# A change to a kernel

A Trainium2 kernel in raw Bass. Each change is traced through the code before it is run; then its result is given, and at the end why.

## The inputs

From the reference program:

~~~python
kernel_name = 'mk_gnn_preln_d1_gnn_r16_673c24'
~~~

The reference program's inputs, by name, type and shape:

~~~text
x: float32 [1024, 512]
src: int32 [16384]
dst: int32 [16384]
L0_gnn_cond: float32 [16, 256, 512]
L0_gnn_bn_w: float32 [512]
L0_gnn_bn_b: float32 [512]
L0_gnn_gcn_in_w: float32 [512, 512]
L0_gnn_gcn_in_b: float32 [512]
L0_gnn_gcn_out_w: float32 [512, 512]
L0_gnn_gcn_out_b: float32 [512]
L0_gnn_Wq: float32 [4, 512, 512]
L0_gnn_Wk: float32 [4, 512, 512]
L0_gnn_Wv: float32 [4, 512, 512]
L0_gnn_Wo: float32 [4, 512, 512]
L0_gnn_ln2_w: float32 [4, 512]
L0_gnn_ln2_b: float32 [4, 512]
L0_gnn_ln3_w: float32 [4, 512]
L0_gnn_ln3_b: float32 [4, 512]
L0_gnn_geglu_w: float32 [4, 512, 4096]
L0_gnn_geglu_b: float32 [4, 4096]
L0_gnn_ffo_w: float32 [4, 2048, 512]
L0_gnn_ffo_b: float32 [4, 512]
~~~

## The kernel

This version passes the check below. Parts that the changes do not touch are left out, as marked.

~~~python
import concourse.bass as bass
from concourse import mybir
from contextlib import ExitStack
def gnn_preln_kernel(
    nc: bass.Bass,
    x: bass.AP,
    src: bass.AP,
    dst: bass.AP,
    condT: bass.AP,
    pieces: bass.AP,
    cols: bass.AP,
    rows: bass.AP,
    out: bass.AP,
):
# ... lines 15 to 22 left out
    P = 128
    N, D = x.shape
    NT, KC = N // P, D // P
    GROUPS = condT.shape[0]
    M = condT.shape[3] // 2
    PAIRS = 4
    E = src.shape[0] * src.shape[1]
    CHUNKS = E // P
    HALF = N // 2
    L = (pieces.shape[0] - 10) // 32
    UNITS = GROUPS * PAIRS
    MG = 8
    PIECES = 4 * MG
    FIRST_PIECES = 10
# ... lines 37 to 49 left out
    with ExitStack() as ctx:
# ... lines 51 to 54 left out
        stage = sb("stage", [P, 2, 1024], f32)
        oT_hi = sb("oT_hi", [P, PAIRS, P], f32r)
        oT_lo = sb("oT_lo", [P, PAIRS, P], f32r)
        o_full = sb("o_full", [P, PAIRS, P], f32)
        full = sb("full", [P, 2, D], f32)
        bias_row = sb("bias_row", [P, D], f32)
        cols_sb = sb("cols_sb", [P, cols.shape[1]], f32)
        ident = sb("ident", [P, P], f32)
        mhalf = sb("mhalf", [P, NT], f32)
        stats = sb("stats", [P, 2, 6], f32)
        mv = sb("mv", [P, 2], f32)
        veps = sb("veps", [P, 1], f32)
        rstd = sb("rstd", [P, 1], f32)
# ... lines 68 to 95 left out
        (h,), (oh_s, oh_d, iota0, iota1, shift, minus, before, ones16, ind, ge, per_col, need_row), (_, raw0) = overlay(
            [("h", [P, NT, D], f32)],
            [("oh_s", [P, RING, P], f16), ("oh_d", [P, RING, HALF], f16), ("iota0", [P, SLOTS + 1], f16),
             ("iota1", [P, HALF], f16), ("shift", [P, HALF], f16), ("minus", [P, P], f16),
             ("before", [P, P], f16), ("ones16", [P, P], f16), ("ind", [P, NT, P], f16),
             ("ge", [P, SLOTS], f16), ("per_col", [P, NT], f16), ("need_row", [P, P], f16)],
# ... lines 102 to 112 left out
        cond_hi, cond_lo, xT3_hi, xT3_lo = cond[0::2], cond[1::2], xT3[0::2], xT3[1::2]
# ... lines 114 to 127 left out
        (d_low, d_high), (xs_hi,), (at16b,), (pe_, pn, q_sb, z2, xT2_hi, xT2_lo), (f0_hi, f0_lo) = overlay(
            [("d_low", [P, CHUNKS, 32], f16), ("d_high", [P, CHUNKS, 32], f16)],
            [("xs_hi", [P, NT, D], f32r)],
            [("at16b", [P, NT, N], i16)],
            [("p_exp", [P, 2, M], f32), ("p_norm", [P, 2, M], f32), ("q_sb", [P, D], f32),
             ("z2", [P, D], f32), ("xT2_hi", [P, KC, P], f32r), ("xT2_lo", [P, KC, P], f32r)],
# ... lines 134 to 147 left out
        pos_in = dig_h[:, 0:2, :].rearrange("p a (c n) -> p (a c) n", n=P)
        strip = ind[:, :, :].rearrange("p b n -> p (b n)")[:, 0:HALF + 3 * P]
        one_of = [ind[:, 3, :], ind[:, 7, :]]
        upto = dig_l[:, 0, :].bitcast(f16).rearrange("p (b n) -> p b n", n=P)
        d5_i = dig_l[:, 1, 0:2 * CHUNKS].bitcast(i32).rearrange("p (a n) -> p a n", a=2)
        blk_i = dig_l[:, 2, 0:CHUNKS].bitcast(i32)
        def xs_of(use, t):
            return xs_2[:, t, :] if use else (xs_a, xs_b)[t // (NT // 2)][:, t % (NT // 2), :]
        ps = ctx.enter_context(nc.psum_tensor("ps", [P, 8, 512], f32))
        sums = ps[:, :, :].rearrange("p a n -> p (a n)")
        K_BANK, V_BANK, S_BANK, T_BANK, PV_BANK, X_BANK, Y_BANK = 0, 1, 2, 3, 4, 6, 7
        at_s = nc.dram_tensor("at_s", [P, NT * N], i16, kind="Internal").ap()
        res_s = nc.dram_tensor("res_s", [N, D], f32, kind="Internal").ap()
        x_in = [sem("x_in0"), sem("x_in1")]
        cols_in, ends_in, row_in = sem("cols_in"), sem("ends_in"), sem("row_in")
        stage_in = [sem("stage_in0"), sem("stage_in1")]
        raw_in = sem("raw_in")
        res_out = [sem("res_out0"), sem("res_out1")]
        res_in = [sem("res_in0"), sem("res_in1")]
        at_out, at_in, out_done = sem("at_out"), sem("at_in"), sem("out_done")
        waited = sem("waited")
# ... lines 169 to 177 left out
        rs = sem("rs")
# ... lines 179 to 181 left out
        c_hi, c_lo = sem("c_hi"), sem("c_lo")
# ... lines 183 to 187 left out
        g_mm, xs_ok, xs_hi_ok, xs_lo_ok, agg_mm, gcn_ok = (
            sem("g_mm"), sem("xs_ok"), sem("xs_hi_ok"), sem("xs_lo_ok"), sem("agg_mm"), sem("gcn_ok"))
        hT_mm = sem("hT_mm")
        w_hi_ok, w_ok = sem("w_hi_ok"), sem("w_ok")
        k_mm, k_hi_ok, k_ok = sem("k_mm"), sem("k_hi_ok"), sem("k_ok")
        v_mm, v_hi_ok, v_ok = sem("v_mm"), sem("v_hi_ok"), sem("v_ok")
# ... lines 194 to 196 left out
        z2_ok, t2_mm, full2_ok, x2_hi_ok, x2_ok = (sem("z2_ok"), sem("t2_mm"), sem("full2_ok"),
                                                   sem("x2_hi_ok"), sem("x2_ok"))
        q_mm, q_ok, qt_mm, qb_hi_ok, qb_ok, qb_zero = (sem("q_mm"), sem("q_ok"), sem("qt_mm"),
                                                       sem("qb_hi_ok"), sem("qb_ok"), sem("qb_zero"))
        o_part_ok = sem("o_part_ok")
        o_hi_ok, o_ok, wo_mm, h_att, z3_ok, h_bias = (sem("o_hi_ok"), sem("o_ok"), sem("wo_mm"),
                                                      sem("h_att"), sem("z3_ok"), sem("h_bias"))
        t3_mm, full3_ok, x3_hi_ok, x3_ok = sem("t3_mm"), sem("full3_ok"), sem("x3_hi_ok"), sem("x3_ok")
        u_mm, gel_ok, ff_ok, f_hi_ok, f_ok, ffo_mm, h_ffo = (
            sem("u_mm"), sem("gel_ok"), sem("ff_ok"), sem("f_hi_ok"), sem("f_ok"), sem("ffo_mm"),
            sem("h_ffo"))
        block = ctx.enter_context(nc.Block())
        def wait_apart(eng, on, value):
            eng.wait_ge(on, value)
            eng.sem_inc(waited, 1)
        def bits(ap):
            return ap.bitcast(f32)
# ... lines 214 to 218 left out
        def up_place(part, a, r):
            return (wg_hi, wg_lo)[part][:, a, 2 * r:2 * r + 2].rearrange("p k v n -> p (k v n)")
# ... lines 221 to 227 left out
        def _(sp):
            sp.dma_start(ends_i[:, 0, :], src).then_inc(ends_in, 16)
            sp.dma_start(ends_i[:, 1, :], dst).then_inc(ends_in, 16)
            for half in range(2):
                r = slice(half * NT // 2, (half + 1) * NT // 2)
                sp.dma_start(x1[:, r, :], x.rearrange("(t p) d -> p t d", p=P)[:, r, :]).then_inc(x_in[half], 16)
            sp.dma_start(cols_sb[:, :], cols).then_inc(cols_in, 16)
            sp.dma_start(bias_row[:, :], rows[0:1, :].partition_broadcast(P)).then_inc(row_in, 16)
            def piece(n, slot, first=False):
                if not first:
                    sp.wait_ge(w_ok, n - 1)
                sp.dma_start(stage[:, slot, :], pieces[n]).then_inc(stage_in[slot], 16)
            piece(0, 0, True)
            piece(1, 1, True)
            for half in range(2):
                r = slice(half * NT // 2, (half + 1) * NT // 2)
                sp.wait_ge(x1_ok, (half + 1) * NT // 2)
# ... lines 245 to 250 left out
            sp.wait_ge(oh_used, CHUNKS + FLUSH * FLUSHES)
            sp.dma_start(raw0[:, :, :].rearrange("p a n -> p (a n)"), condT[0].rearrange("p k n -> p (k n)"))\
              .then_inc(raw_in, 16)
            for n in range(6, 8):
                piece(n, n % 2)
            sp.wait_ge(a_dec, NT)
            sp.dma_start(at_s, at16[:, :, :].rearrange("p t n -> p (t n)")).then_inc(at_out, 16)
            for n in range(8, FIRST_PIECES):
                piece(n, n % 2)
            sp.wait_ge(w_ok, FIRST_PIECES)
# ... lines 261 to 270 stand in the diff
                with sp.Fori(0, MG // 2) as j:
                    for a in range(2):
                        for r in range(4):
                            n = FIRST_PIECES + PIECES * l + 8 * j + 4 * a + r
                            sp.wait_ge(w_ok, n - 1)
                            sp.dma_start(stage[:, r % 2, :], pieces[n]).then_inc(stage_in[r % 2], 16)
                sp.wait_ge(h_bias, GROUPS * l + GROUPS)
# ... lines 278 to 283 stand in the diff
            for half, buf in enumerate((w_hi, w_lo)):
                r = slice(half * NT // 2, (half + 1) * NT // 2)
                sp.dma_start(bits(buf[:, 3]), res_s.rearrange("(t p) d -> p t d", p=P)[:, r, :])\
                  .then_inc(res_in[half], 16)
            for t in range(NT):
                sp.wait_ge(res_ok, t + 1)
                sp.dma_start(out[t * P:(t + 1) * P, :], h[:, t, :]).then_inc(out_done, 16)
# ... lines 291 to 297 stand in the diff
            pool.sem_inc(f_ok, 2)
            pool.sem_inc(x3_ok, 2)
            pool.memset(ident[:, :], 0.0).then_inc(const_ok, 1)
# ... lines 301 to 313 left out
            def rsqrt(k):
                wait_apart(pool, ln, 2 * k + 2)
                pool.tensor_scalar(veps[:, :], mv[:, 1:2], EPS, None, ALU.add).then_inc(rs, 1)
                pool.wait_ge(rs, 2 * k + 1)
                pool.tensor_tensor(rstd[:, :], veps[:, :], mhalf[:, 0:1], ALU.pow).then_inc(rs, 1)
            def w_low(n, slot, hi, lo):
                pool.wait_ge(w_hi_ok, n + 1)
                pool.tensor_tensor(lo, stage[:, slot, :], bits(hi), ALU.subtract).then_inc(w_ok, 1)
            def d_apart(which, out):
                pool.tensor_tensor(out[:, :, :], d5[:, which, :].unsqueeze(2).broadcast_to([P, CHUNKS, 32]),
                                   iota0[:, 0:32].unsqueeze(1).broadcast_to([P, CHUNKS, 32]),
                                   ALU.subtract).then_inc(d_apart_ok, 1)
# ... lines 326 to 330 left out
            pool.tensor_scalar(x_veps[:, :], x_mv[:, :, 1], EPS, None, ALU.add).then_inc(x_rs, 1)
# ... lines 332 to 334 left out
            pool.tensor_tensor(x_nm[:, :], x_mv[:, :, 0], x_rstd[:, :], ALU.mult).then_inc(x_rs, 1)
            pool.wait_ge(x_rs, 3)
            pool.tensor_scalar(x_nm[:, :], x_nm[:, :], -1.0, None, ALU.mult).then_inc(x_rs, 1)
            pool.wait_ge(b_ln, 2 * KC)
            pool.tensor_scalar(x_veps[:, 0:KC], x_mv[:, 0:KC, 1], EPS, None, ALU.add).then_inc(b_rs, 1)
# ... lines 340 to 343 left out
            def zero_q():
                pool.memset(bits(qbd_hi[:, :, :, :]), 0.0).then_inc(qb_zero, 1)
                pool.memset(bits(qbd_lo[:, :, :, :]), 0.0).then_inc(qb_zero, 1)
            def xs_split(use, step):
                for t in range(0, NT, step):
                    pool.wait_ge(xs_hi_ok, NT * use + t + 1)
                    pool.tensor_tensor(xs_lo[:, t, :], xs_of(use, t), bits(xs_hi[:, t, :]), ALU.subtract)\
# ... lines 351 to 356 stand in the diff
                    pool.wait_ge(x2_hi_ok, GROUPS * l + g + 1)
# ... lines 358 to 365 stand in the diff
                    rsqrt(norm0 + 2 * g)
                    rsqrt(norm0 + 2 * g + 1)
                    x2_low(g + 1)
# ... lines 369 to 377 stand in the diff
                    pool.tensor_tensor(f_lo[a][:, c, half * HALF:(half + 1) * HALF], ff[:, s % 2, :],
                                       bits(f_hi[a][:, c, half * HALF:(half + 1) * HALF]),
                                       ALU.subtract).then_inc(f_ok, 1)
                def weights_low(j, a, s):
                    w_low(FIRST_PIECES + PIECES * l + 8 * j + 4 * a + 2 + s, s % 2,
# ... lines 383 to 386 left out
                    f_low(j, a, s)
                def mlp_group(j, a, last=False):
                    for s in range(4):
# ... lines 390 to 404 stand in the diff
                mlp_step(0, 0, 3)
                mlp_group(0, 1)
                with pool.Fori(1, MG // 2 - 1) as j:
                    mlp_group(j, 0)
                    mlp_group(j, 1)
                mlp_group(MG // 2 - 1, 0)
# ... lines 411 to 416 stand in the diff
                                   full[:, t % 2, :].rearrange("p (k n) -> p k n", n=P),
                                   bits(yT_hi[:, :, t * P:(t + 1) * P]), ALU.subtract).then_inc(y_lo, 1)
            xs_split(1, 2)
        @block.scalar
        def _(act):
            def w_high(n, slot, place):
                wait_apart(act, stage_in[slot], 8 * n + (16 if slot == 0 else 8))
                act.activation(place, stage[:, slot, :], ACT.Copy).then_inc(w_hi_ok, 1)
# ... lines 425 to 443 left out
            def d_square(place, n, apart):
                act.wait_ge(d_apart_ok, apart)
                act.activation(place, place, ACT.Square).then_inc(d_sq_ok, 1)
            def d_equal(place, n):
                act.wait_ge(d_sq_ok, n)
                act.activation(place, place, ACT.Relu, bias=1.0, scale=-1.0).then_inc(d_oh_ok, 1)
# ... lines 450 to 470 left out
            def xs_high(use, t):
                act.wait_ge(xs_ok, NT * use + t + 1)
                act.activation(xs_hi[:, t, :], xs_of(use, t), ACT.Copy).then_inc(xs_hi_ok, 1)
# ... lines 474 to 510 left out
            def a_digits(f):
                place = [counts[:, t, HALF:N] if f == 0 else dig_h[:, t, :] for t in range(NT)]
                def fix(t):
                    act.wait_ge(a_round, NT * f + t + 1)
                    act.activation(place[t], place[t], ACT.Copy, bias=-ROUND).then_inc(a_digit, 1)
                def cut_at(t):
                    if f == 2:
                        act.wait_ge(a_acc, 2 * t + 2)
                    act.activation(place[t], ps[:, t, :], ACT.Copy, bias=ROUND, scale=1 / DIGIT).then_inc(a_round, 1)
# ... lines 520 to 542 left out
            for n in range(4, FIRST_PIECES):
                w_high(n, n % 2, attn_place(0, (n - 2) // 2, n % 2))
            act.wait_ge(agg_half, 1)
            act.wait_ge(raw_in, 16)
# ... lines 547 to 552 stand in the diff
                def v_high(u, mc, slot, bank=V_BANK):
                    act.wait_ge(v_mm, u + 1)
                    act.activation(v_hi[:, slot, mc, :], ps[:, bank, :], ACT.Copy).then_inc(v_hi_ok, 1)
                def k_high(u):
                    act.wait_ge(k_mm, u + 1)
                    act.activation(kT_hi[:, :], ps[:, K_BANK, :], ACT.Copy).then_inc(k_hi_ok, 1)
                def x2_high(g):
                    act.wait_ge(full2_ok, g + 1)
                    act.activation(xT2_hi[:, :, :].rearrange("p k n -> p (k n)"), full[:, 0, :], ACT.Copy)\
                        .then_inc(x2_hi_ok, 1)
                def q_copy(g):
                    act.wait_ge(q_mm, g + 1)
                    act.activation(q_sb[:, :], ps[:, Y_BANK, :], ACT.Copy, scale=Q_SCALE).then_inc(q_ok, 1)
                def q_high(g):
                    act.wait_ge(qt_mm, g + 1)
                    for e in range(2):
                        r = slice(64 * e, 64 * e + 64)
                        last = act.activation(
                            qbd_hi[r, :, :, r],
                            ps[r, X_BANK, :].rearrange("d (p b n) -> d p b n", p=PAIRS, b=2), ACT.Copy)
                    last.then_inc(qb_hi_ok, 1)
                def o_high(g):
                    act.wait_ge(o_part_ok, 2 + PAIRS * g + PAIRS)
                    act.activation(oT_hi[:, :, :], o_full[:, :, :], ACT.Copy).then_inc(o_hi_ok, 1)
                def x3_high(t):
                    act.wait_ge(t3_mm, NT * l + t + 1)
                    wait_apart(act, x3_ok, NT * l + t + 1)
# ... lines 580 to 586 left out
                    act.activation(xT3_hi[t // 4][:, :, t % 4 * P:(t % 4 + 1) * P],
                                   full[:, t % 2, :].rearrange("p (k n) -> p k n", n=P), ACT.Copy)\
                        .then_inc(x3_hi_ok, 1)
                def unit(u, g, p, par, last=False, first=False, opens_last=False):
                    act.wait_ge(mx_ok, u + 1)
                    for b in range(2):
                        e = act.activation(pe_[:, b, :], ps[:, S_BANK, b * M:(b + 1) * M], ACT.Exp,
                                           bias=nmx[:, b:b + 1], accum_out=rsum[:, b:b + 1])
                    e.then_inc(exp_ok, 1)
                    if not (last and p == 3):
                        k_high(u + 1)
                    if opens_last:
                        x3_high(0)
                    if p == 2 and last:
                        x3_high(3)
                    if p == 3 and last:
                        x3_high(4)
                    if p == 3 and not last:
# ... lines 605 to 611 stand in the diff
                    if p == 1 and last:
                        for r in range(2):
                            w_high(FIRST_PIECES + PIECES * l + r, r, up_place(0, 0, r))
                    act.wait_ge(t_mm, u + 1)
                    act.activation(pT[:, :, 0, :], ps[:, T_BANK, :].rearrange("p (c n) -> p c n", n=P),
                                   ACT.Copy)\
                        .then_inc(pT_hi_ok, 1)
                    if p == 1 and not last:
                        x2_high(g + 1)
                    if p == 2 and not last:
                        q_copy(g + 1)
                    if p == 1 and last:
                        x3_high(2)
                    if p == 3 and last:
                        x3_high(5)
                def body(g, par, last=False, ahead=True):
                    u, gg = UNITS * l + PAIRS * g, GROUPS * l + g
                    for p in range(1, 4):
                        unit(u + p, gg, p, par, last)
                        if ahead and p == 2:
                            raw_here(g + 2)
                            cond_high(g + 2, par, 0, stage)
                        if ahead and p == 3:
# ... lines 635 to 653 stand in the diff
                body(GROUPS - 2, 0, ahead=False)
                body(GROUPS - 1, 1, last=True, ahead=False)
                o_high(GROUPS * l + GROUPS - 1)
# ... lines 657 to 690 left out
            act.wait_ge(w_ok, FIRST_PIECES + PIECES * L)
            act.wait_ge(c_lo, 2 * GROUPS * L + 2)
# ... lines 693 to 704 left out
        def _(dve):
            dve.sem_inc(o_part_ok, 2)
            dve.sem_inc(h_att, 1)
            def norm_stats(k, parts):
                for n, part in enumerate(parts):
                    st = dve.bn_stats(stats[:, n, :], part)
                st.then_inc(ln, 1)
                wait_apart(dve, ln, 2 * k + 1)
                dve.bn_aggr(mv[:, :], stats[:, 0:len(parts), :].rearrange("p a s -> p (a s)"))\
                    .then_inc(ln, 1)
            def norm_wait(k):
                dve.wait_ge(ln, 2 * k + 2)
                dve.wait_ge(rs, 2 * k + 2)
            def norm(k, parts):
                norm_stats(k, parts)
                norm_wait(k)
# ... lines 721 to 735 left out
            def x_stats_of(half):
                tiles = range(half * NT // 2, (half + 1) * NT // 2)
# ... lines 738 to 803 left out
            def cond_low(n, slot, part, raw):
                wait_apart(dve, c_hi, 2 * n + part + 1)
                place = slice(2 * part, 2 * part + 2)
                dve.tensor_tensor(cond_lo[slot][:, place, :].rearrange("p k n -> p (k n)"), raw[:, part, :],
                                  bits(cond_hi[slot][:, place, :].rearrange("p k n -> p (k n)")), ALU.subtract)\
                    .then_inc(c_lo, 1)
# ... lines 810 to 872 left out
            def take_low(f, t):
# ... lines 874 to 877 left out
                else:
                    dve.scalar_tensor_tensor(dig_l[:, t, :], dig_h[:, t, :], -DIGIT, ps[:, t, :],
                                             ALU.mult, ALU.add).then_inc(a_low, 1)
            def add_middle(t):
                low, high = counts[:, t, 0:HALF], counts[:, t, HALF:N]
                dve.wait_ge(a_low, NT + t + 1)
                dve.tensor_tensor(low, low, dig_l[:, t, :], ALU.add).then_inc(a_acc, 1)
                dve.tensor_tensor(high, high, dig_h[:, t, :], ALU.add).then_inc(a_acc, 1)
            def at_low(t, use=0):
                dve.wait_ge(a_hi, NT * use + t + 1)
                dve.tensor_tensor(at_lo[:, t, :], (at16, at16b)[use][:, t, :], bits(at_hi[:, t, :]), ALU.subtract)\
                    .then_inc(a_lo, 1)
            def add_last(t):
# ... lines 891 to 895 left out
                dve.scalar_tensor_tensor(at16[:, t, low], dig_l[:, t, :], FLUSHES * MID_LOW, counts[:, t, low],
                                         ALU.add, ALU.add).then_inc(a_dec, 1)
# ... lines 898 to 933 left out
            dve.wait_ge(c_lo, 2)
            def gcn(use):
                if use:
                    for half in range(2):
                        for t in range(half * NT // 2, (half + 1) * NT // 2):
                            dve.wait_ge(g_mm, NT * use + t + 1)
                            dve.tensor_scalar(xs_of(use, t), ps[:, t, :], dinv[:, t:t + 1], None, ALU.mult)\
                                .then_inc(xs_ok, 1)
                        for t in range(half * NT // 2 + 1, (half + 1) * NT // 2, 2):
                            dve.wait_ge(xs_hi_ok, NT * use + t + 1)
                            dve.tensor_tensor(xs_lo[:, t, :], xs_of(use, t), bits(xs_hi[:, t, :]), ALU.subtract)\
                                .then_inc(xs_lo_odd, 1)
                dve.wait_ge(row_in, 16 if use == 0 else 16 * (L + 2))
                for t in range(NT):
# ... lines 948 to 961 stand in the diff
                    dve.wait_ge(v_hi_ok, u + 1)
                    dve.tensor_tensor(v_lo[:, slot, mc, :], ps[:, bank, :], bits(v_hi[:, slot, mc, :]),
                                      ALU.subtract).then_inc(v_ok, 1)
# ... lines 965 to 1007 left out
                def unit(u, g, p, par, last=False, first=False, t=0):
                    ln2 = p == 0 and not (isinstance(t, int) and t == GROUPS - 1)
                    ln3 = p == 1 and not (isinstance(t, int) and t == 0)
                    softmax(u)
                    if not (last and p == 3):
                        k_low(u + 1)
                    if ln2:
                        norm_stats(norm0 + (1 if first else 2 * t), [h[:, t + 1, :]])
                    if ln3:
                        residual(t - 1, norm0 + 2 * t + (0 if last else 1))
                    if p == 3 and not last:
# ... lines 1019 to 1030 stand in the diff
                    dve.tensor_tensor(pT[:, :, 1, :], ps[:, T_BANK, :].rearrange("p (c n) -> p c n", n=P),
                                      bits(pT[:, :, 0, :]), ALU.subtract)\
                        .then_inc(pT_ok, 1)
                    if not (last and p == 3):
# ... lines 1035 to 1040 stand in the diff
                    wait_apart(dve, h_att, GROUPS * l + g + 2)
                    norm_stats(k, [h[:, g, :]])
                def z3_of(g, k):
# ... lines 1044 to 1055 stand in the diff
                        unit(u + p, gg, p, par, last, t=g)
                    if ahead:
                        cond_low(GROUPS * l + g + 2, par, 0, stage)
                    if not last:
                        unit(u + 4, gg + 1, 0, 1 - par, t=g + 1)
                        if ahead:
                            cond_low(GROUPS * l + g + 2, par, 1, stage)
# ... lines 1063 to 1082 stand in the diff
                    body(2 * i + 2, 0)
                body(GROUPS - 3, 1)
                body(GROUPS - 2, 0, ahead=False)
                body(GROUPS - 1, 1, last=True, ahead=False)
                def mlp_step(j, a, s):
                    n = 32 * l + 8 * j + 4 * a + s
                    c = s % 2
                    dve.wait_ge(f_ok, n + 1)
                    dve.wait_ge(gel_ok, n + 1)
                    dve.scalar_tensor_tensor(
# ... lines 1093 to 1108 stand in the diff
                mlp_add(0, 0)
                with dve.Fori(1, MG // 2) as j:
                    for s in range(4):
                        mlp_step(j, 0, s)
                    mlp_add(j - 1, 1)
                    for s in range(4):
                        mlp_step(j, 1, s)
# ... lines 1116 to 1123 stand in the diff
                    dve.wait_ge(y_lo, KC + t - 1)
                dve.tensor_copy(full[:, t % 2, :], ps[:, t, :]).then_inc(bnf_ok, 1)
            for t in range(NT):
                at_low(t, use=1)
            gcn(1)
        @block.tensor
        def _(pe):
# ... lines 1131 to 1153 left out
            for half in range(2):
                part = slice(4 * half, 4 * half + 4)
# ... lines 1156 to 1168 left out
            for c in range(CHUNKS):
# ... lines 1170 to 1191 left out
                if c in range(76, 76 + 6 * NT, 6):
                    t = (c - 76) // 6
                    if t == 0:
                        pe.wait_ge(y_lo, KC)
                        pe.wait_ge(w_ok, 2)
# ... lines 1197 to 1226 left out
            def aggregate(use):
                def one(s, t):
                    r = slice(t * P, (t + 1) * P)
                    return product(ps[:, t, :], [(at_hi[:, s, r], at_lo[:, s, r], xs_hi[:, s, :], xs_lo[:, s, :])],
                                   first=(s == 0), last=(s == NT - 1))
# ... lines 1232 to 1238 left out
                def free(t):
                    if use:
                        pe.wait_ge(xs_ok, NT * use + t + 1)
# ... lines 1242 to 1252 left out
                    has(s)
                for t in range(NT):
                    for s in range(NT // 2, NT):
# ... lines 1256 to 1262 stand in the diff
                    product(ps[:, K_BANK, :], [(w_hi[:, 1, k, r], w_lo[:, 1, k, r],
                                                cond_hi[slot][:, k, :], cond_lo[slot][:, k, :])
                                               for k in range(KC)]).then_inc(k_mm, 1)
                def v_product(u, mc, slot, bank=V_BANK):
                    if u is not None:
                        pe.wait_ge(v_ok, u)
                    r = slice(mc * P, (mc + 1) * P)
                    product(ps[:, bank, :], [(cond_hi[slot][:, k, r], cond_lo[slot][:, k, r],
                                                w_hi[:, 2, k, :], w_lo[:, 2, k, :])
                                               for k in range(KC)]).then_inc(v_mm, 1)
# ... lines 1273 to 1289 left out
                def pv_product(u, p, slot):
                    pe.wait_ge(pT_ok, u + 1)
                    pe.wait_ge(o_part_ok, u + 1)
                    for b in range(2):
# ... lines 1294 to 1299 left out
                            pe.matmul(upper, v_lo[:, slot, 2 * b + c, r], pT[:, 2 * b + c, 0, :],
                                      start=False, stop=False)
                        last = pe.matmul(both, v_hi[:, slot, 2 * b + 1, r],
                                         pT[:, 2 * b + 1, :, :].rearrange("p t n -> p (t n)"),
                                         start=False, stop=True)
                    last.then_inc(pv_mm, 1)
                def t2(g):
                    pe.wait_ge(z2_ok, g + 1)
                    for k in range(KC):
                        last = pe.transpose(ps[:, X_BANK, k * P:(k + 1) * P], z2[:, k * P:(k + 1) * P], ident[:, :])
                    last.then_inc(t2_mm, 1)
                def q_product(g, first=False):
                    pe.wait_ge(x2_ok, g + 1)
                    if not first:
                        pe.wait_ge(h_att, g)
                    product(ps[:, Y_BANK, :], [(xT2_hi[:, k, :], xT2_lo[:, k, :], w_hi[:, 0, k, :], w_lo[:, 0, k, :])
                                               for k in range(KC)]).then_inc(q_mm, 1)
                def q_transpose(g):
                    pe.wait_ge(q_ok, g + 1)
                    for p in range(PAIRS):
                        last = pe.transpose(ps[:, X_BANK, p * P:(p + 1) * P], q_sb[:, p * P:(p + 1) * P], ident[:, :])
                    last.then_inc(qt_mm, 1)
# ... lines 1322 to 1325 left out
                def t3(t):
                    pe.wait_ge(z3_ok, NT * l + t + 1)
                    if t in (1, 3, 5):
                        pe.wait_ge(full3_ok, NT * l + {1: 1, 3: 3, 5: 5}[t])
                    for k in range(KC):
                        last = pe.transpose(ps[:, T3_BANK[t], k * P:(k + 1) * P], z3[:, t, k * P:(k + 1) * P],
                                            ident[:, :])
                    last.then_inc(t3_mm, 1)
# ... lines 1334 to 1342 left out
                def unit(u, g, p, par, last=False, first=False, opens_last=False, group0=False):
                    if not (last and p == 3):
                        k_product(u + 1, (p + 1) % 4, par if p < 3 else 1 - par)
                    if opens_last:
                        t3(0)
                    if p == 1 and not group0:
                        wo_product(g - 1)
                    if p == 3 and not last:
                        q_transpose(g + 1)
                    if p == 3 and last:
                        pe.wait_ge(full3_ok, NT * l + 4)
                        mlp_product(0, 0, 0, 1, slice(0, 2 * P))
                    if not first:
# ... lines 1356 to 1362 stand in the diff
                    if p == 2 and last:
                        t3(3)
                        pe.wait_ge(w_ok, FIRST_PIECES + PIECES * l + 2)
                        pe.wait_ge(x3_ok, 2 + NT * l + 2)
                        mlp_product(0, 0, 0, 0, slice(0, 2 * P))
                    if p == 3 and last:
                        pe.wait_ge(x3_ok, 2 + NT * l + 4)
                        mlp_product(0, 0, 0, 0, slice(2 * P, HALF))
                    p_transpose(u)
                    if not (last and p == 3):
                        s_product(u + 1, g if p < 3 else g + 1, (p + 1) % 4)
                    if p == 2 and not last:
                        q_product(g + 1)
                    if p == 1 and not last:
                        t2(g + 1)
                    if p == 1 and last:
                        pe.wait_ge(v_ok, UNITS * l + UNITS)
                        t3(2)
                    if p == 2 and last:
                        t3(4)
                    if p == 3 and last:
                        t3(5)
                        mlp_product(0, 0, 0, 1, slice(2 * P, HALF)).then_inc(u_mm, 1)
                def body(g, i, par, last=False):
                    u, gg = UNITS * l + PAIRS * g, GROUPS * l + g
                    for p in range(1, 4):
                        unit(u + p, gg, p, par, last, group0=isinstance(g, int) and g == 0)
                    if not last:
                        unit(u + 4, gg + 1, 0, 1 - par, opens_last=isinstance(g, int) and g == GROUPS - 2)
                    else:
# ... lines 1393 to 1407 stand in the diff
                with pe.Fori(0, GROUPS // 2 - 2) as i:
                    body(2 * i + 1, i, 1)
# ... lines 1410 to 1413 left out
                def mlp_up(j, a):
                    pe.wait_ge(w_ok, FIRST_PIECES + PIECES * l + 8 * j + 4 * a + 1)
                    for s in range(4):
                        mlp_step(j, a, s)
                def mlp_down(j, a, first=False):
                    pe.wait_ge(w_ok, FIRST_PIECES + PIECES * l + 8 * j + 4 * a + 3)
                    pe.wait_ge(f_ok, 2 + 32 * l + 8 * j + 4 * a + 4)
                    for t in range(NT):
                        if not (first and t < 4):
                            pe.wait_ge(h_ffo, 64 * l + 16 * j + 8 * a + t - 3)
# ... lines 1424 to 1426 left out
                                                      for c in range(2)]).then_inc(ffo_mm, 1)
                pe.wait_ge(o_part_ok, 2 + UNITS * l + UNITS - 1)
                t3(6)
# ... lines 1430 to 1438 stand in the diff
                mlp_product(0, 0, 2, 0, slice(2 * P, HALF))
                mlp_product(0, 0, 2, 1, slice(2 * P, HALF)).then_inc(u_mm, 1)
# ... lines 1441 to 1449 left out
            pe.wait_ge(h_ffo, 64 * L)
# ... lines 1451 to 1454 left out
            pe.wait_ge(w_ok, FIRST_PIECES + PIECES * L)
# ... lines 1456 to 1459 left out
def _arrays(inputs):
    import numpy as np
    a = {n.replace("L0_gnn_", ""): np.asarray(v) for n, v in inputs.items()}
    D = a["x"].shape[1]
    P, L = 128, a["Wq"].shape[0]
# ... lines 1465 to 1496 left out
~~~

## The check

Each version is built for the chip and then run in the instruction-level simulator with its race detector on. The run must end, and the outputs must be finite and agree with the reference within bounds. A version can fail by a data race, a semaphore race, a deadlock, NaN or inf, wrong values, a read of memory that it has not written, or a refusal by the build. The simulator fills memory that was never written with NaN and refuses most reads of bytes that still belong to an earlier tile.

## Change 1, to the kernel above

~~~diff
--- before.py
+++ after.py
@@ -261,10 +261,12 @@
             def load_raw(g):
                 sp.dma_start(stage[:, :, :].rearrange("p a n -> p (a n)"),
                              condT[g].rearrange("p k n -> p (k n)")).then_inc(raw_in, 16)
+            sp.wait_ge(c_lo, 2)
+            load_raw(1)
             sp.wait_ge(gcn_ok, NT)
             sp.dma_start(bias_row[:, :], rows[1:2, :].partition_broadcast(P)).then_inc(row_in, 16)
             with sp.Fori(0, L) as l:
-                with sp.Fori(1, GROUPS) as g:
+                with sp.Fori(2, GROUPS) as g:
                     sp.wait_ge(c_lo, 2 * GROUPS * l + 2 * g)
                     load_raw(g)
                 wait_apart(sp, c_lo, 2 * GROUPS * l + 2 * GROUPS)
@@ -278,6 +280,8 @@
                 sp.dma_start(bias_row[:, :], rows[bass.ds(2 + l, 1), :].partition_broadcast(P)).then_inc(row_in, 16)
                 sp.wait_ge(w_ok, FIRST_PIECES + PIECES * l + PIECES)
                 load_raw(0)
+                wait_apart(sp, c_lo, 2 * GROUPS * l + 2 * GROUPS + 2)
+                load_raw(1)
             sp.wait_ge(ffo_mm, 64 * L - NT)
             sp.dma_start(at16b[:, :, :].rearrange("p t n -> p (t n)"), at_s).then_inc(at_in, 16)
             sp.wait_ge(w_ok, FIRST_PIECES + PIECES * L)
@@ -291,7 +295,7 @@
             sp.wait_ge(out_done, 16 * NT)
             for s in range(2):
                 sp.wait_ge(res_out[s], 16)
-            sp.wait_ge(raw_in, 16 * GROUPS * L + 16)
+            sp.wait_ge(raw_in, 16 * GROUPS * L + 32)
             sp.wait_ge(at_out, 16)
         @block.gpsimd
         def _(pool):
@@ -351,6 +355,7 @@
                         .then_inc(xs_lo_ok, 1)
             pool.wait_ge(a_lo, NT)
             zero_q()
+            rsqrt(0)
             with pool.Fori(0, L) as l:
                 norm0 = 2 * NT * l
                 def x2_low(g):
@@ -358,8 +363,6 @@
                     pool.tensor_tensor(xT2_lo[:, :, :].rearrange("p k n -> p (k n)"), full[:, 0, :],
                                        bits(xT2_hi[:, :, :].rearrange("p k n -> p (k n)")),
                                        ALU.subtract).then_inc(x2_ok, 1)
-                rsqrt(norm0)
-                x2_low(0)
                 rsqrt(norm0 + 1)
                 x2_low(1)
                 with pool.Fori(1, GROUPS - 1) as g:
@@ -369,9 +372,11 @@
                 def x3_low(t):
                     r = slice(t % 4 * P, (t % 4 + 1) * P)
                     pool.wait_ge(x3_hi_ok, NT * l + t + 1)
-                    pool.tensor_tensor(xT3_lo[t // 4][:, :, r],
-                                       full[:, t % 2, :].rearrange("p (k n) -> p k n", n=P),
-                                       bits(xT3_hi[t // 4][:, :, r]), ALU.subtract).then_inc(x3_ok, 1)
+                    for ks in (slice(0, 2), slice(2, KC)):
+                        last = pool.tensor_tensor(xT3_lo[t // 4][:, ks, r],
+                                                  full[:, t % 2, :].rearrange("p (k n) -> p k n", n=P)[:, ks, :],
+                                                  bits(xT3_hi[t // 4][:, ks, r]), ALU.subtract)
+                    last.then_inc(x3_ok, 1)
                 def f_low(j, a, s):
                     half, c = s // 2, s % 2
                     pool.wait_ge(f_hi_ok, 32 * l + 8 * j + 4 * a + s + 1)
@@ -390,15 +395,11 @@
                         mlp_step(j, a, s, not (last and s >= 2))
                 x3_low(0)
                 x3_low(1)
-                for r in range(2):
-                    w_low(FIRST_PIECES + PIECES * l + r, r, up_place(0, 0, r), up_place(1, 0, r))
-                    if r == 0:
-                        rsqrt(norm0 + 2 * NT - 2)
+                rsqrt(norm0 + 2 * NT - 2)
                 for t in range(2, 7):
                     x3_low(t)
                 rsqrt(norm0 + 2 * NT - 1)
                 weights_low(0, 0, 0)
-                x3_low(7)
                 f_low(0, 0, 0)
                 mlp_step(0, 0, 1)
                 mlp_step(0, 0, 2)
@@ -411,6 +412,7 @@
                 mlp_group(MG // 2 - 1, 1, last=True)
                 wait_apart(pool, f_ok, 2 + 32 * l + 32)
                 zero_q()
+                rsqrt(norm0 + 2 * NT)
             for t in range(NT):
                 pool.wait_ge(y_hi, KC + t + 1)
                 pool.tensor_tensor(yT_lo[:, :, t * P:(t + 1) * P],
@@ -547,6 +549,7 @@
             for part in range(2):
                 cond_high(0, 0, part, raw0)
             act.wait_ge(at_out, 16)
+            act.wait_ge(agg_mm, NT)
             with act.Fori(0, L) as l:
                 def raw_here(n):
                     wait_apart(act, raw_in, 16 * GROUPS * l + 16 * n + 16)
@@ -605,7 +608,7 @@
                         q_high(g + 1)
                     if p == 0 and not first:
                         o_high(g - 1)
-                    if not (last and p >= 1 or first):
+                    if not (last and p >= 1):
                         v_high(u + 3, (p + 3) % 4, par if p == 0 else 1 - par)
                     if opens_last:
                         x3_high(1)
@@ -635,19 +638,18 @@
                             cond_high(g + 2, par, 1, stage)
                     if not last:
                         unit(u + 4, gg + 1, 0, 1 - par, opens_last=isinstance(g, int) and g == GROUPS - 2)
-                for mc in range(2):
-                    v_high(UNITS * l + mc, mc, 0, V_BANK + mc)
-                x2_high(GROUPS * l)
-                v_high(UNITS * l + 2, 2, 0, V_BANK + 2)
-                k_high(UNITS * l)
-                q_copy(GROUPS * l)
-                act.wait_ge(qb_zero, 2 * l + 2)
-                q_high(GROUPS * l)
-                v_high(UNITS * l + 3, 3, 0, V_BANK + 3)
-                unit(UNITS * l, GROUPS * l, 0, 0, first=True)
                 raw_here(1)
                 for part in range(2):
                     cond_high(1, 1, part, stage)
+                v_high(UNITS * l, 0, 0, V_BANK)
+                x2_high(GROUPS * l)
+                v_high(UNITS * l + 1, 1, 0, V_BANK + 1)
+                q_copy(GROUPS * l)
+                k_high(UNITS * l)
+                act.wait_ge(qb_zero, 2 * l + 2)
+                q_high(GROUPS * l)
+                v_high(UNITS * l + 2, 2, 0, V_BANK + 2)
+                unit(UNITS * l, GROUPS * l, 0, 0, first=True)
                 with act.Fori(0, GROUPS // 2 - 1) as i:
                     body(2 * i, 0)
                     body(2 * i + 1, 1)
@@ -948,14 +950,22 @@
                     dve.wait_ge(agg_mm, NT * use + t + 1)
                     dve.scalar_tensor_tensor(h[:, t, :], ps[:, t, :], dinv[:, t:t + 1], bias_row[:, :],
                                              ALU.mult, ALU.add).then_inc(gcn_ok, 1)
+                    if not use and t == 1:
+                        dve.wait_ge(gcn_ok, 1)
+                        norm_stats(0, [h[:, 0, :]])
                     if use:
                         half = t // (NT // 2)
                         dve.wait_ge(gcn_ok, NT + t + 1)
                         dve.wait_ge(res_in[half], 16)
                         dve.tensor_tensor(h[:, t, :], h[:, t, :], bits((w_hi, w_lo)[half][:, 3, t % (NT // 2), :]),
                                           ALU.add).then_inc(res_ok, 1)
+            def z2_of(g, k):
+                norm_wait(k)
+                dve.tensor_scalar(z2[:, :], h[:, g, :], mv[:, 0:1], rstd[:, 0:1],
+                                  ALU.subtract, ALU.mult).then_inc(z2_ok, 1)
             gcn(0)
             dve.wait_ge(gcn_ok, NT)
+            z2_of(0, 0)
             with dve.Fori(0, L) as l:
                 norm0 = 2 * NT * l
                 def v_low(u, mc, slot, bank=V_BANK):
@@ -1019,12 +1029,14 @@
                         q_low(g + 1)
                     if not first:
                         o_part(u - 1, (p + 3) % 4)
-                    if not (last and p >= 1 or first):
+                    if not (last and p >= 1):
                         v_low(u + 3, (p + 3) % 4, par if p == 0 else 1 - par)
                     if p == 0 and not first:
                         o_low(g - 1)
+                    if p == 2 and last:
+                        up_low(1)
                     if ln2:
-                        z2_of(t + 1, 1 if first else 2 * t)
+                        z2_of(t + 1, norm0 + (1 if first else 2 * t))
                     if ln3:
                         z3_of(t - 1, norm0 + 2 * t + (0 if last else 1))
                     dve.wait_ge(pT_hi_ok, u + 1)
@@ -1035,6 +1047,8 @@
                         maxima(u + 1)
                     if p == 1 and not last:
                         x2_full(g + 1)
+                    if p == 1 and last:
+                        up_low(0)
                 def residual(g, k):
                     dve.wait_ge(wo_mm, GROUPS * l + g + 1)
                     dve.tensor_tensor(h[:, g, :], h[:, g, :], ps[:, Y_BANK, :], ALU.add).then_inc(h_att, 1)
@@ -1044,12 +1058,25 @@
                     norm_wait(k)
                     dve.tensor_scalar(z3[:, g, :], h[:, g, :], mv[:, 0:1], rstd[:, 0:1],
                                       ALU.subtract, ALU.mult).then_inc(z3_ok, 1)
-                    dve.wait_ge(z3_ok, GROUPS * l + g + 1)
-                    dve.tensor_tensor(h[:, g, :], h[:, g, :], bias_row[:, :], ALU.add).then_inc(h_bias, 1)
-                def z2_of(g, k):
-                    norm_wait(norm0 + k)
-                    dve.tensor_scalar(z2[:, :], h[:, g, :], mv[:, 0:1], rstd[:, 0:1],
-                                      ALU.subtract, ALU.mult).then_inc(z2_ok, 1)
+                def add_bias(tiles):
+                    for t in tiles:
+                        dve.tensor_tensor(h[:, t, :], h[:, t, :], bias_row[:, :], ALU.add).then_inc(h_bias, 1)
+                def up_low(r):
+                    n = FIRST_PIECES + PIECES * l + r
+                    wait_apart(dve, w_hi_ok, n + 1)
+                    dve.tensor_tensor(up_place(1, 0, r), stage[:, r, :], bits(up_place(0, 0, r)), ALU.subtract)\
+                        .then_inc(w_ok, 1)
+                def x2_low(g):
+                    dve.wait_ge(x2_hi_ok, g + 1)
+                    dve.tensor_tensor(xT2_lo[:, :, :].rearrange("p k n -> p (k n)"), full[:, 0, :],
+                                      bits(xT2_hi[:, :, :].rearrange("p k n -> p (k n)")),
+                                      ALU.subtract).then_inc(x2_ok, 1)
+                def x3_low(t):
+                    r = slice(t % 4 * P, (t % 4 + 1) * P)
+                    wait_apart(dve, x3_hi_ok, NT * l + t + 1)
+                    wait_apart(dve, x3_ok, 2 + NT * l + t)
+                    dve.tensor_tensor(xT3_lo[t // 4][:, :, r], full[:, t % 2, :].rearrange("p (k n) -> p k n", n=P),
+                                      bits(xT3_hi[t // 4][:, :, r]), ALU.subtract).then_inc(x3_ok, 1)
                 def body(g, par, last=False, ahead=True):
                     u, gg = UNITS * l + PAIRS * g, GROUPS * l + g
                     for p in range(1, 4):
@@ -1063,20 +1090,17 @@
                     else:
                         o_part(u + 3, 3)
                         o_low(gg)
-                norm_stats(norm0, [h[:, 0, :]])
-                z2_of(0, 0)
-                for mc in range(2):
-                    v_low(UNITS * l + mc, mc, 0, V_BANK + mc)
+                for part in range(2):
+                    cond_low(GROUPS * l + 1, 1, part, stage)
                 x2_full(GROUPS * l)
-                v_low(UNITS * l + 2, 2, 0, V_BANK + 2)
+                v_low(UNITS * l, 0, 0, V_BANK)
+                x2_low(GROUPS * l)
+                v_low(UNITS * l + 1, 1, 0, V_BANK + 1)
                 k_low(UNITS * l)
                 q_low(GROUPS * l)
-                v_low(UNITS * l + 3, 3, 0, V_BANK + 3)
+                v_low(UNITS * l + 2, 2, 0, V_BANK + 2)
                 maxima(UNITS * l)
                 unit(UNITS * l, GROUPS * l, 0, 0, first=True)
-                for part in range(2):
-                    cond_low(GROUPS * l + 1, 1, part, stage)
-                dve.wait_ge(row_in, 16 * l + 32)
                 body(0, 0)
                 with dve.Fori(0, GROUPS // 2 - 2) as i:
                     body(2 * i + 1, 1)
@@ -1093,16 +1117,25 @@
                         ff[:, s % 2, :], ps[:, step_bank(j, a, s, 0), :],
                         cols_sb[:, bass.ds(COL["geglu_b"] + 32 * l + 4 * j + 2 * a + c, 1)],
                         gel[:, s % 2, :], ALU.add, ALU.mult).then_inc(ff_ok, 1)
-                def mlp_add(j, a):
+                def mlp_add(j, a, last=False):
                     for t in range(NT):
                         dve.wait_ge(ffo_mm, 64 * l + 16 * j + 8 * a + t + 1)
                         dve.tensor_tensor(h[:, t, :], h[:, t, :], ps[:, 4 + t % 4, :], ALU.add)\
                             .then_inc(h_ffo, 1)
+                        if last and t == 1:
+                            wait_apart(dve, h_ffo, 64 * l + 64 - NT + 1)
+                            norm_stats(norm0 + 2 * NT, [h[:, 0, :]])
                 residual(NT - 1, norm0 + 2 * NT - 1)
                 z3_of(NT - 1, norm0 + 2 * NT - 1)
                 mlp_step(0, 0, 0)
+                x3_low(NT - 1)
+                dve.wait_ge(row_in, 16 * l + 32)
+                dve.wait_ge(z3_ok, GROUPS * l + GROUPS)
+                add_bias(range(0, 2))
                 mlp_step(0, 0, 1)
+                add_bias(range(2, 5))
                 mlp_step(0, 0, 2)
+                add_bias(range(5, NT))
                 mlp_step(0, 0, 3)
                 for s in range(4):
                     mlp_step(0, 1, s)
@@ -1116,8 +1149,9 @@
                     mlp_add(j, 0)
                 for part in range(2):
                     cond_low(GROUPS * l + GROUPS, 0, part, stage)
-                mlp_add(MG // 2 - 1, 1)
-                dve.wait_ge(h_ffo, 64 * l + 64)
+                mlp_add(MG // 2 - 1, 1, last=True)
+                wait_apart(dve, h_ffo, 64 * l + 64)
+                z2_of(0, norm0 + 2 * NT)
             for t in range(NT):
                 dve.wait_ge(hT_mm, t + 1)
                 if t >= 2:
@@ -1256,7 +1290,7 @@
                         last = one(s, t)
                     last.then_inc(agg_mm, 1)
             aggregate(0)
-            pe.wait_ge(gcn_ok, NT)
+            pe.wait_ge(gcn_ok, V_BANK + 2)
             with pe.Fori(0, L) as l:
                 def k_product(u, p, slot):
                     r = slice(p * P, (p + 1) * P)
@@ -1356,7 +1390,7 @@
                         pv_product(u - 1, (p + 3) % 4, par if p else 1 - par)
                     if p == 1 and not last:
                         wait_apart(pe, c_lo, 2 * (g + 1) + 2)
-                    if not (last and p >= 1 or first):
+                    if not (last and p >= 1):
                         v_product(u + 3, (p + 3) % 4, par if p == 0 else 1 - par)
                     if opens_last:
                         t3(1)
@@ -1393,15 +1427,14 @@
                         pv_product(u + 3, 3, par)
                 pe.wait_ge(w_ok, PIECES * l + FIRST_PIECES)
                 wait_apart(pe, c_lo, 2 * GROUPS * l + 2)
-                for mc in range(2):
-                    v_product(None, mc, 0, V_BANK + mc)
+                v_product(None, 0, 0, V_BANK)
                 t2(GROUPS * l)
+                v_product(None, 1, 0, V_BANK + 1)
+                q_product(GROUPS * l, first=True)
+                k_product(UNITS * l, 0, 0)
+                q_transpose(GROUPS * l)
                 v_product(None, 2, 0, V_BANK + 2)
-                k_product(UNITS * l, 0, 0)
-                q_product(GROUPS * l, first=True)
-                q_transpose(GROUPS * l)
-                v_product(None, 3, 0, V_BANK + 3)
-                pe.wait_ge(v_ok, UNITS * l + 3)
+                pe.wait_ge(v_ok, UNITS * l + 2)
                 s_product(UNITS * l, GROUPS * l, 0)
                 unit(UNITS * l, GROUPS * l, 0, 0, first=True)
                 body(0, 0, 0)
@@ -1430,9 +1463,9 @@
                 mlp_product(0, 0, 1, 0)
                 wo_product(GROUPS * l + GROUPS - 1)
                 mlp_product(0, 0, 1, 1).then_inc(u_mm, 1)
-                t3(7)
                 pe.wait_ge(x3_ok, 2 + NT * l + 6)
                 mlp_product(0, 0, 2, 0, slice(0, 2 * P))
+                t3(7)
                 pe.wait_ge(ff_ok, 32 * l + 1)
                 mlp_product(0, 0, 2, 1, slice(0, 2 * P))
                 pe.wait_ge(x3_ok, 2 + NT * l + NT)
~~~

### Trace

1. The diff, hunk by hunk.
 - SP: `load_raw(1)` into `stage` once before the loop and again at each layer end; the inner loop starts at 2; the final `raw_in` target grows by 16.
 - Pool: `rsqrt(0)` before the loop and `rsqrt(norm0 + 2 * NT)` at layer end; `x2_low(0)`, the two `w_low` calls and `x3_low(7)` are removed; `x3_low` is cut into two halves.
 - ACT: a wait on `agg_mm`; `raw_here(1)` and its `cond_high` move to the loop top; the starting V/K/Q order changes, with three V chunks before unit 0.
 - DVE: `norm_stats(0, ...)` moves into `gcn(0)`; `z2_of(0, 0)` moves before the loop; `up_low`, `x2_low`, `x3_low(7)` and `add_bias` are new; the layer end gains `norm_stats(norm0 + 2 * NT, ...)` and `z2_of(0, norm0 + 2 * NT)`.
 - PE: a weaker `gcn_ok` wait (3), a new opening order, `v_ok` wait 2 instead of 3, and `t3(7)` later.

2. Sizes. `ps` has 8 banks of 512 fp32 and is indexed by `t` over NT, so NT = 8, N = 1024, HALF = 512; PAIRS * P gives D = 512 and KC = 4. `ps[:, S_BANK, b*M:(b+1)*M]` for two b gives M = 256.

3. Raw loads. Before the loop `raw_in` gets 16 from `raw0` and 16 from `load_raw(1)`. `raw_here(1)` at l = 0 waits for 32. Groups 2 to 7 bring it to 128; the layer end brings 144 and 160, and at l = 1 `raw_here(1)` waits 128 + 32 = 160. The final target 16*8*L + 32 agrees. Does the layer-end load overwrite `stage` while group 0 is still read? SP waits `c_lo` 2*8*l + 18, reached when both `cond_low(GROUPS*l+GROUPS, 0, part, stage)` are done, and each follows its `c_hi`. Closed.

4. Opening PSUM banks. K, V, S, T, PV, X, Y are 0, 1, 2, 3, 4, 6, 7. V chunk 0 goes to bank 1, chunk 1 to bank 2 (S), chunk 2 to bank 3 (T). Does `s_product` overwrite chunk 1? It follows `pe.wait_ge(v_ok, UNITS * l + 2)`, so `v_low` of chunk 1 has read bank 2. Does `p_transpose(0)` overwrite chunk 2? Unit 0 now runs `v_product(u + 3, ...)` first, which waits `v_ok` >= 3. Closed. The wait `gcn_ok` >= 3 frees banks 0 to 2 only, but chunk 1 already comes after `t2`, whose `z2_ok` follows DVE's wait for `gcn_ok` NT; banks 3, 6, 7 come later still.

5. Inside the layer loop `w_ok` now has two incrementers. Can Pool's `weights_low(0,0,0)` (piece 2) raise it before `up_low(1)`? Pool first passes `rsqrt(norm0 + 2*NT - 1)`, waiting on the `ln` from `residual(NT - 1, ...)`, issued on DVE after `up_low(1)` of unit p == 2. The Trainium skill's VectorE queue is strict FIFO, so the order holds. SP's piece 2 waits for `up_low(0)`, so slot 0 is free.

6. `x3_ok` and `x2_ok`. DVE's `x3_low(7)` waits `x3_ok` 2 + 8l + 7, which is Pool's tiles 0 to 6. Only the second half in Pool's split increments, so the count per tile remains one. DVE's `x2_low(GROUPS*l)` precedes the stats that Pool's `rsqrt(norm0 + 1)` needs before `x2_low(1)`. Both hold.

7. Deadlock about `t3(7)`? DVE runs `mlp_step(0,0,0)`, then `x3_low(7)`. The first `u_mm` on PE does not need tile 7; `t3(7)` needs `z3_ok` from `z3_of(7)`, issued before that step. PE then waits `ff_ok` 32l+1, given by the step. No cycle.

8. Bias. `add_bias` covers 2 + 3 + 3 = 8 tiles, after `row_in` and `z3_ok`; `h_bias` reaches 8l + 8 as SP expects. `mlp_add(0, 0)` waits `ffo_mm`, which needs `f_ok` through step 3, behind all `add_bias`. Closed.

9. Norm numbers. Norm 0 lies before the loop, and layer l's end makes norm 16l + 16, the next layer's first. Pool's `rsqrt` calls match in order, so waits 2k+1 and 2k+2 are met. The norm at the end of the last layer has no consumer, but it still writes `z2`.

10. Where does `z2` live? One overlay gives the alternatives `d_low, d_high`, `xs_hi`, `at16b`, the list `p_exp, p_norm, q_sb, z2, xT2_hi, xT2_lo`, and `f0`. Laid in order, `p_exp` and `p_norm` take 2 KiB each, `q_sb` 2 KiB, so `z2` covers bytes 6144 to 8192 per partition. `at16b` [P, 8, 1024] i16 covers 0 to 16384 and contains it.
 For the write before the loop, `xs_hi` has been read: `gcn_ok` NT follows all of `agg_mm`. For middle layers, `f0` was last read by the a = 0 down products, and `z2_of` comes after `h_ffo` 64l + 64. Both are fine.

11. Last layer, l = L-1. SP leaves the loop after `c_lo` 16l + 18, which DVE supplies before `mlp_add(MG // 2 - 1, 1, last=True)`. It then runs `sp.wait_ge(ffo_mm, 64 * L - NT)` and `sp.dma_start(at16b[...], at_s)`. That wait only covers the a = 0 down products; it says nothing about DVE's tail.
 Meanwhile DVE does `wait_apart(dve, h_ffo, 64 * l + 64)` and `z2_of(0, norm0 + 2 * NT)`, whose `norm_wait` looks at `ln` and `rs` only. `z2_of` writes bytes 6144 to 8192.
 Is anything between them? DVE does not wait on `at_in` before that write, and SP waits for neither `z2_ok` nor `h_ffo` 64L before its DMA. The first later DVE wait touching `at16b` is `a_hi` in `at_low`, after `z2_of`. `load_raw(1)`'s wait on `c_lo` does not help, since that `c_lo` precedes `z2_of`. So the DMA write and the `z2` write are unordered in both directions.
 Before the change the last write to `z2` was `z2_of(7, ...)` within attention, long before 64L - 8 products, so the wait sufficed.

12. Remaining place: ACT's `cond_high(1, 1, ...)` at the loop top may now overlap the previous layer's last down products. What shares bytes with that slot is in left-out lines, so nothing rests on it.

13. Weighing. The counts, banks and shared semaphores close. The extra `z2_of` of the last layer hits memory being filled by the `at16b` load, with no order on any schedule; values of the second aggregation may suffer too, but the race detector meets the unordered pair first. Forecast: a data race at the end of the last layer.

Verdict before the run: it fails with a data race (chance of passing: 6 in 100).

### Result

The version failed with a data race.

~~~text
RaceCondition: Single-core race (core 0)
WRITE(z2) without proper synchronization with prior op WRITE(at16b) that updates at_in to 16, but this WRITE only waited on at_in >= 0. The prior op is SDMA packets on HWDGE queue of SP (qSPDynamicHW) engines 0,1,2,3,4,5,6,7,8,9,10,11,12,13,14,15 (#186 on engine 0).
Prior Instruction I-224 :  SP DMACopy wait:S[ffo_mm]>=248 out=[dt.int16@at16b_set:[[8192, 128], [1, 8192]]] in=[dt.int16@at_s_set:[[8192, 128], [1, 8192]]] queue=qSPDynamicHW mode=Copy oob_is_err=True cce_op=AluOpType.bypass single_packet=False ant_dge_precooked=True  update:S[at_in]+=16
Current Instruction I-4503 : DVE TensorScalarPtr wait:S[rs]>=R[DVE_tmp_4499] out=[dt.float32@z2_set:[[512, 128], [1, 512]]] in=[dt.float32@h_set:[[4096, 128], [1, 512]], dt.float32@mv_set:[[2, 128], [1, 1]], dt.float32@rstd_set:[[1, 128], [1, 1]]] op0=AluOpType.subtract reverse0=False op1=AluOpType.mult reverse1=False apply_transpose=False is_tensor_scalar_addr=False is_scalar_tensor_tensor=False is_tensor_tensor_scan=False negate_second_output=False  update:S[z2_ok]++1
~~~

## Trying a fix

Step 11 found this fault. I-224 is SP's `at16b` load, released at `ffo_mm` 248 (L = 4); I-4503 is DVE's closing `z2_of`, waiting only on `rs`, with `at_in` at 0. SP must also wait for that write: `z2_ok` reaches 1 + 8L = 33.

~~~diff
--- before.py
+++ after.py
@@ -284,4 +284,5 @@
                 load_raw(1)
             sp.wait_ge(ffo_mm, 64 * L - NT)
+            sp.wait_ge(z2_ok, GROUPS * L + 1)
             sp.dma_start(at16b[:, :, :].rearrange("p t n -> p (t n)"), at_s).then_inc(at_in, 16)
             sp.wait_ge(w_ok, FIRST_PIECES + PIECES * L)
~~~

`z2_ok` gets one increment before the loop and eight per layer, all from DVE, so 33 is reached only by the closing write. That write needs `ffo_mm`, `h_ffo`, `ln` and `rs`, none of which needs `at_in`, so no cycle forms. Both orders of the old wait stay. The run had already passed the repeated layer ends; the main risk is a hidden second race in the tail, where left-out lines share places. Chance of passing: 82 in 100.

The patched version passed the check.

The pass confirms that the wait closes the reported race and that no cycle or second fault reported by the check lay behind it; the patched version was not run on a chip. The patch cures the fault: the load of `at16b` now follows the closing `z2` write. The early first norm stays. Given up is the load's possible overlap with the last eight down products, their additions and that norm. The last layer's `z2` remains unused.

## Why change 1 failed

The deciding rule is that two writes to shared bytes on different queues have no order without a semaphore; it comes from the message and from the Trainium skill's page "Trainium Architecture — The Big Picture", by which the engines run in parallel and synchronize only through semaphores. In the original kernel the DMA was safe because the last `z2` write was `z2_of(7, ...)` in attention. A chip could be harmed: if `z2` lands after the DMA, it corrupts `at16b` before the second aggregation. A `z2` that lands first is dead and harmless.

The trace in hindsight. The forecast was right, and by the real cause: step 11 decided it. One phrase there is false: "That wait only covers the a = 0 down products". 248 of 256 covers every batch of eight except the very last, earlier a = 1 batches included. The conclusion stands. In step 4, "banks 3, 6, 7 come later still" is wrong for bank 6: `t2` itself writes it, before chunk 1. That write is behind the same `z2_ok` wait, so step 4's conclusion holds.

Step 10's byte range, 6144 to 8192, assumes that the left-out `overlay` lays the list in order; the message confirms that `z2` and `at16b` overlap, not the range. The printed shapes confirm NT = 8: `h` has 4096 elements a row and `at16b` 8192. Recounting `raw_in`, `c_lo`, `v_ok`, `x3_ok` and `h_bias` gives the trace's values. Step 12 rests on left-out lines; the patched version leaves those lines as they are, and its pass in the simulator does not settle a chip.

To carry over. When a loop's end computes the next iteration's first value early, check the last iteration: that extra write may land in overlaid memory which the code after the loop already loads under a wait chosen for the old last use.
